# A change to a kernel

A Trainium2 kernel in raw Bass. Each change is traced through the code before it is run; then its result is given, and at the end why.

## The inputs

From the reference program:

~~~python
kernel_name = 'mk_adaln_attn_ffn_d1_seqx_r8_ec3b6a'
~~~

The reference program's inputs, by name, type and shape:

~~~text
x: float32 [8, 128, 256]
cond_2048: float32 [8, 256]
L0_cond_coupling: float32 [256, 256]
L0_cond_bias: float32 [256]
L0_attn_qkv: float32 [256, 768]
L0_attn_o_proj: float32 [256, 256]
L0_attn_gamma: float32 [256]
L0_attn_beta: float32 [256]
L0_cond2_Wq: float32 [16, 128, 8]
L0_cond2_Wk: float32 [16, 128, 8]
L0_cond2_Wv: float32 [16, 128, 8]
L0_cond2_Wo: float32 [128, 128]
L0_ffn_w_gate_up: float32 [2048, 256]
L0_ffn_w_down: float32 [256, 1024]
~~~

## The kernel

This version passes the check below. Parts that the changes do not touch are left out, as marked.

~~~python
from contextlib import ExitStack
import concourse.bass as bass
from concourse import mybir
P = 128
B, T, N = 8, 128, 256
NC = N // P
COLS = NC * B
TOK = B * T
HALF = 512
INTER = 1024
NJ = INTER // P
HEADS, DK = 16, 8
DT = 0.01
EPS_P = 0.08
ALPHA, BETA, CLAMP = 0.7, 0.8, 20.0
P_SHIFT = ALPHA / BETA
E2 = 0.5 * DT * EPS_P
LN_EPS = 1e-5
NEG = -1e30
MASKED = -3e38
GATE_UP_COLS = NC * 2 * INTER
W_COLS = GATE_UP_COLS + NJ * N
SPLIT_STEPS = 96
SPLIT_COLS = W_COLS // SPLIT_STEPS
STEP = [0.5 * DT, 0.5 * DT, DT, DT / 6.0]
LINEAR = [1.0 + 0.5 * DT, 0.5 * DT, DT, 1.0 / 3.0 + DT / 6.0]
CUBIC = [0.5 * DT / 3.0, 0.5 * DT / 3.0, DT / 3.0, DT / 18.0]
ALU = mybir.AluOpType
ACT = mybir.ActivationFunctionType
F32 = mybir.dt.float32
F16 = mybir.dt.float16
F32R = mybir.dt.float32r
U32 = mybir.dt.uint32
AX_X = mybir.AxisListType.X
EXPONENT = 0x7F800000
def fhn_attention_ffn(nc, x_feat, x_tok, cond_feat, cond_row, coupling_t, bias, wq_t, wk_t, wv_t,
                      wo, gamma, beta, wq2_t, wk2_t, wv2_t, wo2, w_gate_up_t, w_down_t, out):
    with ExitStack() as ctx:
        def sb(name, shape, dt=F32):
            return ctx.enter_context(nc.sbuf_tensor(name, shape, dt))
        def sem(name):
            return ctx.enter_context(nc.semaphore(name))
        psum = ctx.enter_context(nc.psum_tensor("psum", [P, 8, HALF], F32))
        qtok = sb("qtok", [P, B, N])
        xf = qtok[:, :, :].rearrange("p b n -> p (b n)").rearrange("p (t c) -> p t c", c=COLS)
        xt = sb("xt", [P, B, N])
        cf = sb("cf", [P, COLS])
        ct = sb("ct", [P, NC, N])
        bias_sb = sb("bias_sb", [P, NC])
# ... lines 50 to 63 left out
        ident = sb("ident", [P, P])
        causal = sb("causal", [P, T])
        cmax = sb("cmax", [P, 1])
        ones_row = sb("ones_row", [1, P])
        call = sb("call", [1, 1])
        cclip = sb("cclip", [1, 1])
        cpow = sb("cpow", [1, 2])
        cscale = sb("cscale", [P, 2])
        cscaled = sb("cscaled", [P, NC, N])
        c_hi = sb("c_hi", [P, NC, N], F16)
        c_lo = sb("c_lo", [P, NC, N], F16)
        gain = sb("gain", [P, 4])
        bias_d = sb("bias_d", [P, NC])
        drive = sb("drive", [P, T + 1, COLS])
        q = sb("q", [P, 4, COLS])
        q1 = sb("q1", [P, COLS])
        p1 = sb("p1", [P, COLS])
        p_sum1, p_sum2, p_sum3, p_next = [sb(n, [P, COLS]) for n in ("p_sum1", "p_sum2", "p_sum3", "p_next")]
        p2 = sb("p2", [P, COLS])
        p3 = sb("p3", [P, COLS])
        p4 = sb("p4", [P, COLS])
        rate = sb("rate", [P, 4, COLS])
        affine = sb("affine", [P, 4, COLS])
        drive_less_p = sb("drive_less_p", [P, COLS])
        square = sb("square", [P, 4, COLS])
        q_drive = sb("q_drive", [P, COLS])
        drive_now = sb("drive_now", [P, COLS])
        q_2drive = sb("q_2drive", [P, COLS])
        q_sum1 = sb("q_sum1", [P, COLS])
        q_sum2 = sb("q_sum2", [P, COLS])
        q_sum3 = sb("q_sum3", [P, COLS])
        poly = sb("poly", [P, 4, COLS])
        base = sb("base", [P, 4, COLS])
        th = psum[:, 2, 0:COLS]
        q_act = psum[:, 3, 0:COLS]
        coupling_sum = psum[:, :, :].rearrange("p (s b) n -> p s b n", s=2)
        th_hi = sb("th_hi", [P, COLS], F16)
        th_lo = sb("th_lo", [P, COLS], F16)
        trace = sb("trace", [P, T, COLS])
        xn = drive[:, 0:T, :].rearrange("p t c -> p (t c)").rearrange("p (b n) -> p b n", b=B)
# ... lines 104 to 106 left out
        resid = sb("resid", [P, B, N])
        stats = sb("stats", [P, B, 6])
# ... lines 109 to 136 left out
        ext2 = sb("ext2", [P, 2, NC, N])
        ht_hi = sb("ht_hi", [P, NC, TOK], F32R)
# ... lines 139 to 147 left out
        cond_in = sem("cond_in")
        bias_in = sem("bias_in")
        xf_in = sem("xf_in")
# ... lines 151 to 154 left out
        ffn_in = sem("ffn_in")
        zeroed = sem("zeroed")
        consts = sem("consts")
        cmax_done = sem("cmax_done")
        ones_done = sem("ones_done")
        cmax_row = sem("cmax_row")
        cpow_all = sem("cpow_all")
        cprep = sem("cprep")
        c_split = sem("c_split")
        bias_done = sem("bias_done")
        drive_done = sem("drive_done")
        gain_done = sem("gain_done")
        q_ready = [sem(f"q_ready{s}") for s in range(4)]
        act_ready = [q_ready[0]] + [sem(f"act_ready{s}") for s in range(1, 4)]
        clip_ready = sem("clip_ready")
        p_next_ready = sem("p_next_ready")
        hi_ready = [sem(f"hi_ready{s}") for s in range(4)]
        tanh_ready = [sem(f"tanh_ready{s}") for s in range(4)]
        lo_ready = [sem(f"lo_ready{s}") for s in range(4)]
        coupled = [sem(f"coupled{s}") for s in range(4)]
        square_ready = [sem(f"square_ready{s}") for s in range(4)]
        poly_ready = [sem(f"poly_ready{s}") for s in range(4)]
        base_ready = [sem(f"base_ready{s}") for s in range(4)]
        p_ready = [sem(f"p_ready{s}") for s in range(4)]
        drive_less_p_ready = sem("drive_less_p_ready")
        q_sum3_ready = sem("q_sum3_ready")
        q_drive_ready = sem("q_drive_ready")
        sums_ready = sem("sums_ready")
        drive_fed = sem("drive_fed")
        saved = sem("saved")
        w_hi_done = sem("w_hi_done")
# ... lines 186 to 243 left out
        def _(sp):
            sp.dma_start(ct[:, :, :], coupling_t).then_inc(ct_in, 16)
            sp.dma_start(cf[:, :], cond_feat).then_inc(cond_in, 16)
            sp.dma_start(bias_sb[:, :], bias).then_inc(bias_in, 16)
            sp.dma_start(xf[:, :, :], x_feat).then_inc(xf_in, 16)
            for dst, src in ((wqt, wq_t), (wkt, wk_t), (wvt, wv_t), (wo_sb, wo)):
                sp.dma_start(dst[:, :, :], src).then_inc(attn_in, 16)
            for dst, src in ((gam, gamma), (bet, beta)):
                sp.dma_start(dst[:, :], src).then_inc(attn_in, 16)
            sp.dma_start(wq2[:, :], wq2_t).then_inc(w2_in, 16)
            sp.dma_start(wk2[:, :], wk2_t).then_inc(w2_in, 16)
            sp.dma_start(wo2_sb[:, :], wo2).then_inc(w2_in, 16)
            for h in range(HEADS):
                sp.dma_start(wv2[h * DK:(h + 1) * DK, :], wv2_t).then_inc(w2_in, 16)
            sp.dma_start(hm[:, :, :].rearrange("p b n -> p (b n)"),
                         cond_row.partition_broadcast(P)).then_inc(hm_in, 16)
            sp.dma_start(xt[:, :, :], x_tok).then_inc(xt_in, 16)
            sp.dma_start(w_ffn[:, 0:GATE_UP_COLS].rearrange("p (k o) -> p k o", k=NC),
                         w_gate_up_t).then_inc(ffn_in, 16)
            sp.dma_start(w_ffn[:, GATE_UP_COLS:W_COLS].rearrange("p (j n) -> p j n", j=NJ),
                         w_down_t).then_inc(ffn_in, 16)
            for b in range(B):
                sp.wait_ge(y_done, b + 1)
                sp.dma_start(out[b, :, :], yout[:, b, :]).then_inc(out_done, 16)
            sp.wait_ge(out_done, 16 * B)
        @block.gpsimd
        def _(pool):
# ... lines 271 to 276 left out
            nc.gpsimd.affine_select(out=causal[:, :], in_=causal[:, :], compare_op=ALU.is_ge, fill=MASKED,
                                    base=0, pattern=[[-1, T]], channel_multiplier=1).then_inc(consts, 1)
            pool.sem_inc(saved, 1)
            nc.gpsimd.memset(drive[:, T, :], 0.0).then_inc(drive_done, 1)
            pool.wait_ge(drive_done, 3)
            nc.gpsimd.tensor_copy(drive_now[:, :], drive[:, 0, :]).then_inc(drive_fed, 1)
            def step(t, between):
                pool.wait_ge(clip_ready, t + 1)
                pool.wait_ge(drive_fed, t + 1)
                nc.gpsimd.tensor_tensor(q_drive[:, :], q1[:, :], drive_now[:, :], ALU.add).then_inc(q_drive_ready, 1)
                nc.gpsimd.tensor_tensor(q_sum1[:, :], drive_now[:, :], q1[:, :], ALU.subtract)
                pool.wait_ge(q_drive_ready, t + 1)
                nc.gpsimd.tensor_tensor(q_2drive[:, :], q_drive[:, :], drive_now[:, :],
                                        ALU.add).then_inc(sums_ready, 1)
                pool.wait_ge(sums_ready, t + 1)
                pool.wait_ge(drive_less_p_ready, t + 1)
                nc.gpsimd.tensor_copy(drive_now[:, :], drive[:, t + 1, :]).then_inc(drive_fed, 1)
                between(t)
                pool.wait_ge(clip_ready, t + 2)
                nc.gpsimd.tensor_copy(trace[:, t, :], q1[:, :]).then_inc(saved, 1)
            def split_weights(t):
                first = (t - (T - SPLIT_STEPS)) * SPLIT_COLS
                piece = slice(first, first + SPLIT_COLS)
                nc.gpsimd.tensor_copy(w_hi[:, piece], w_ffn[:, piece]).then_inc(w_hi_done, 1)
                pool.wait_ge(w_hi_done, t - (T - SPLIT_STEPS) + 1)
                nc.gpsimd.tensor_tensor(w_lo[:, piece], w_ffn[:, piece], w_hi[:, piece].bitcast(F32),
                                        ALU.subtract).then_inc(w_split, 1)
            for t in range(T - SPLIT_STEPS):
                step(t, lambda t: None)
            pool.wait_ge(ffn_in, 32)
            for t in range(T - SPLIT_STEPS, T):
                step(t, split_weights)
            pool.wait_ge(hm_in, 16)
            nc.gpsimd.tensor_scalar(km[:, :, :], hm[:, :, :], -1.0, 1.0, ALU.mult, ALU.add).then_inc(km_done, 1)
            pool.wait_ge(km_done, 1)
# ... lines 312 to 318 left out
        def _(act):
            act.wait_ge(xf_in, 16)
            act.wait_ge(bias_done, 2)
            for c in range(NC):
                nc.scalar.activation(drive[:, 0:T, c * B:(c + 1) * B], xf[:, :, c * B:(c + 1) * B],
                                     ACT.Identity, bias=bias_d[:, c:c + 1],
                                     scale=0.5 * DT).then_inc(drive_done, 1)
            for now in range(1, T + 1):
                for s in range(4):
                    act.wait_ge(act_ready[s], now)
                    state = q_act if s else q[:, 0, :]
                    nc.scalar.activation(th_hi[:, :], state, ACT.Tanh).then_inc(hi_ready[s], 1)
                    nc.scalar.activation(th, state, ACT.Tanh).then_inc(tanh_ready[s], 1)
                    if s:
                        nc.scalar.activation(square[:, s, :], state, ACT.Square,
                                             scale=CUBIC[s] ** 0.5).then_inc(square_ready[s], 1)
# ... lines 335 to 360 left out
            def values_out(i):
                act.wait_ge(vo_psum, 2 * i + 2)
                nc.scalar.activation(vo[:, 4 * i + 2:4 * i + 4, :].rearrange("p a n -> p (a n)"),
                                     psum[:, 5 + 2 * i, :], ACT.Copy).then_inc(vo_act, 1)
# ... lines 365 to 406 left out
        def _(dve):
# ... lines 408 to 412 left out
            nc.vector.tensor_scalar(bias_d[:, :], bias_sb[:, :], -P_SHIFT, 0.5 * DT, ALU.add,
                                    ALU.mult).then_inc(bias_done, 2)
            dve.wait_ge(cmax_row, 1)
            nc.vector.reduce_max(call[:, :], psum[0:1, 3, 0:P], AX_X).then_inc(cprep, 1)
            dve.wait_ge(cprep, 1)
            nc.vector.tensor_scalar(cclip[:, :], call[:, :], 2.0 ** -100, None, ALU.max).then_inc(cprep, 1)
            dve.wait_ge(cprep, 2)
            nc.vector.tensor_scalar(cpow[:, 0:1].bitcast(U32), cclip[:, :].bitcast(U32), EXPONENT, None,
                                    ALU.bitwise_and).then_inc(cprep, 1)
            nc.vector.tensor_scalar(cpow[:, 1:2].bitcast(U32), cclip[:, :].bitcast(U32), EXPONENT, EXPONENT,
                                    ALU.bitwise_and, ALU.bitwise_xor).then_inc(cprep, 1)
            dve.wait_ge(cpow_all, 1)
            nc.vector.tensor_copy(cscale[:, :], psum[:, 4, 0:2]).then_inc(cprep, 1)
            dve.wait_ge(cprep, 5)
            nc.vector.tensor_scalar(cscaled[:, :, :], ct[:, :, :], cscale[:, 1:2], 2.0 ** 12, ALU.mult,
                                    ALU.mult).then_inc(cprep, 1)
            for s in range(4):
                nc.vector.tensor_scalar(gain[:, s:s + 1], cscale[:, 0:1], STEP[s] * 2.0 ** -13, None,
                                        ALU.mult).then_inc(gain_done, 1)
            dve.wait_ge(cprep, 6)
            nc.vector.tensor_copy(c_hi[:, :, :], cscaled[:, :, :]).then_inc(cprep, 1)
            dve.wait_ge(cprep, 7)
            nc.vector.tensor_tensor(c_lo[:, :, :], cscaled[:, :, :], c_hi[:, :, :],
                                    ALU.subtract).then_inc(c_split, 1)
            dve.wait_ge(cond_in, 16)
            nc.vector.tensor_scalar(p1[:, :], cf[:, :], -P_SHIFT, None, ALU.add).then_inc(p_ready[0], 1)
            nc.vector.tensor_copy(q1[:, :], cf[:, :]).then_inc(clip_ready, 1)
            dve.sem_inc(p_next_ready, 1)
            nc.vector.tensor_copy(q[:, 0, :], cf[:, :]).then_inc(q_ready[0], 1)
            dve.wait_ge(gain_done, 4)
            dve.wait_ge(drive_fed, 1)
            def axpy(dst, a, scalar, b, op1=ALU.add):
                return stt(out=dst, in0=a, scalar=scalar, in1=b, op0=ALU.mult, op1=op1)
            def cubic(s, qs, now):
                dve.wait_ge(square_ready[s], now)
                stt(out=poly[:, s, :], in0=square[:, s, :], scalar=LINEAR[s], in1=qs, op0=ALU.subtract,
                    op1=ALU.mult).then_inc(poly_ready[s], 1)
            def split_tanh(s, now):
                dve.wait_ge(tanh_ready[s], now)
                nc.vector.tensor_tensor(th_lo[:, :], th, th_hi[:, :], ALU.subtract).then_inc(lo_ready[s], 1)
            def sum_base(s, linear, now):
                dve.wait_ge(poly_ready[s], now)
                axpy(base[:, s, :], linear, 1.0 / 3.0 if s == 3 else 1.0, poly[:, s, :],
                     ALU.subtract).then_inc(base_ready[s], 1)
            def add_coupling(s, now):
                dve.wait_ge(coupled[s], now)
                following = (s + 1) % 4
                copies = [(q[:, following, :], q_ready[following])]
                if following:
                    copies.insert(0, (q_act, act_ready[following]))
                for dst, ready in copies:
                    stt(out=dst.rearrange("p (c b) -> p c b", c=NC), in0=coupling_sum[:, s % 2, 0:NC, 0:B],
                        scalar=gain[:, s:s + 1], in1=base[:, s, :].rearrange("p (c b) -> p c b", c=NC),
                        op0=ALU.mult, op1=ALU.add).then_inc(ready, 1)
            for now, after in zip(range(1, T + 1), range(2, T + 2)):
                dve.wait_ge(p_ready[0], now)
                axpy(drive_less_p[:, :], p1[:, :], -0.5 * DT, drive_now[:, :]).then_inc(drive_less_p_ready, 1)
                dve.wait_ge(clip_ready, now)
                stt(out=square[:, 0, :], in0=q1[:, :], scalar=CUBIC[0], in1=q1[:, :], op0=ALU.mult,
                    op1=ALU.mult).then_inc(square_ready[0], 1)
                split_tanh(0, now)
                cubic(0, q1[:, :], now)
                axpy(rate[:, 0, :], p1[:, :], -BETA, q1[:, :])
                sum_base(0, drive_less_p[:, :], now)
                nc.vector.tensor_tensor(affine[:, 0, :], drive_less_p[:, :], q1[:, :], ALU.add)
                dve.wait_ge(base_ready[0], now)
                axpy(p2[:, :], rate[:, 0, :], E2, p1[:, :]).then_inc(p_ready[1], 1)
                add_coupling(0, now)
                dve.wait_ge(p_ready[1], now)
                axpy(affine[:, 1, :], rate[:, 0, :], -0.5 * DT * E2, affine[:, 0, :])
                dve.wait_ge(q_ready[1], now)
                axpy(rate[:, 1, :], p2[:, :], -BETA, q[:, 1, :])
                split_tanh(1, now)
                cubic(1, q[:, 1, :], now)
                axpy(p_sum1[:, :], rate[:, 0, :], DT * EPS_P / 6.0, p1[:, :])
                sum_base(1, affine[:, 1, :], now)
                dve.wait_ge(sums_ready, now)
                axpy(p3[:, :], rate[:, 1, :], E2, p1[:, :]).then_inc(p_ready[2], 1)
                dve.wait_ge(base_ready[1], now)
                nc.vector.tensor_tensor(q_sum2[:, :], q_sum1[:, :], q[:, 1, :], ALU.add)
                add_coupling(1, now)
                dve.wait_ge(p_ready[2], now)
                axpy(affine[:, 2, :], p3[:, :], -DT, q_2drive[:, :])
                dve.wait_ge(q_ready[2], now)
                axpy(rate[:, 2, :], p3[:, :], -BETA, q[:, 2, :])
                split_tanh(2, now)
                cubic(2, q[:, 2, :], now)
                dve.wait_ge(drive_fed, after)
                axpy(p_sum2[:, :], rate[:, 1, :], DT * EPS_P / 3.0, p_sum1[:, :])
                sum_base(2, affine[:, 2, :], now)
                axpy(p4[:, :], rate[:, 2, :], 2.0 * E2, p1[:, :]).then_inc(p_ready[3], 1)
                dve.wait_ge(base_ready[2], now)
                axpy(q_sum3[:, :], q[:, 2, :], 2.0, q_sum2[:, :]).then_inc(q_sum3_ready, 1)
                add_coupling(2, now)
                dve.wait_ge(q_sum3_ready, now)
                axpy(affine[:, 3, :], p4[:, :], -0.5 * DT, q_sum3[:, :])
                dve.wait_ge(q_ready[3], now)
                axpy(rate[:, 3, :], p4[:, :], -BETA, q[:, 3, :])
                split_tanh(3, now)
                cubic(3, q[:, 3, :], now)
                dve.wait_ge(saved, now)
                axpy(p_sum3[:, :], rate[:, 2, :], DT * EPS_P / 3.0, p_sum2[:, :])
                sum_base(3, affine[:, 3, :], now)
                dve.wait_ge(base_ready[3], now)
                axpy(p_next[:, :], rate[:, 3, :], DT * EPS_P / 6.0, p_sum3[:, :]).then_inc(p_next_ready, 1)
                add_coupling(3, now)
                dve.wait_ge(p_next_ready, after)
                nc.vector.tensor_scalar(p1[:, :], p_next[:, :], -CLAMP - P_SHIFT, CLAMP - P_SHIFT, ALU.max,
                                        ALU.min).then_inc(p_ready[0], 1)
                dve.wait_ge(q_ready[0], after)
                nc.vector.tensor_scalar(q1[:, :], q[:, 0, :], -CLAMP, CLAMP, ALU.max,
# ... lines 524 to 636 left out
        def _(pe):
# ... lines 638 to 640 left out
            nc.tensor.transpose(psum[0:1, 3, 0:P], cmax[:, :], ident[:, :]).then_inc(cmax_row, 1)
            pe.wait_ge(ones_done, 1)
            pe.wait_ge(cprep, 4)
            mm(psum[:, 4, 0:2], ones_row[:, :], cpow[:, :], start=True, stop=True).then_inc(cpow_all, 1)
            pe.wait_ge(c_split, 1)
            def couple(s, m, part, th_part, start, stop):
                for k in range(NC):
                    last = mm(coupling_sum[:, s % 2, m, 0:B], part[:, k, m * P:(m + 1) * P],
                              th_part[:, k * B:(k + 1) * B], start=(start and k == 0), stop=(stop and k == NC - 1))
                return last
            for now in range(1, T + 1):
                for s in range(4):
                    pe.wait_ge(hi_ready[s], now)
                    for m in range(NC):
                        couple(s, m, c_hi, th_hi, True, False)
                        couple(s, m, c_lo, th_hi, False, False)
                    pe.wait_ge(lo_ready[s], now)
                    for m in range(NC):
                        last = couple(s, m, c_hi, th_lo, False, True)
                    last.then_inc(coupled[s], 1)
            pe.wait_ge(saved, T + 1)
            pe.wait_ge(q_ready[0], T + 1)
# ... lines 663 to 824 left out
def kernel(x, cond_2048, L0_cond_coupling, L0_cond_bias, L0_attn_qkv, L0_attn_o_proj, L0_attn_gamma,
# ... lines 826 to 829 left out
    def chunks(a):
        a = np.asarray(a)
        a = a.reshape(a.shape[0] // P, P, *a.shape[1:])
        return np.ascontiguousarray(np.moveaxis(a, 0, 1))
# ... lines 834 to 857 left out
    args = [nc.dram_tensor(f"in_{k}", a.shape, mybir.dt.from_np(a.dtype), kind="ExternalInput").ap()
            for k, a in arrays.items()]
    out = nc.dram_tensor("out_y", (B, T, N), F32, kind="ExternalOutput").ap()
# ... lines 861 to 864 left out
~~~

## The check

Each version is built for the chip and then run in the instruction-level simulator with its race detector on. The run must end, and the outputs must be finite and agree with the reference within bounds. A version can fail by a data race, a semaphore race, a deadlock, NaN or inf, wrong values, a read of memory that it has not written, or a refusal by the build. The simulator fills memory that was never written with NaN and refuses most reads of bytes that still belong to an earlier tile.

## Change 1, to the kernel above

~~~diff
--- before.py
+++ after.py
@@ -25,6 +25,19 @@
 STEP = [0.5 * DT, 0.5 * DT, DT, DT / 6.0]
 LINEAR = [1.0 + 0.5 * DT, 0.5 * DT, DT, 1.0 / 3.0 + DT / 6.0]
 CUBIC = [0.5 * DT / 3.0, 0.5 * DT / 3.0, DT / 3.0, DT / 18.0]
+FIRST = 16
+P_OF_P = [1.0 - E2 * BETA, 1.0 - E2 * BETA + (E2 * BETA) ** 2,
+          1.0 - 2.0 * E2 * BETA * (1.0 - E2 * BETA + (E2 * BETA) ** 2)]
+P_SIXTH = DT * EPS_P / 6.0
+R2 = [-BETA * P_OF_P[0], -BETA * E2]
+R3 = [-BETA * P_OF_P[1], BETA * BETA * E2 * E2, -BETA * E2]
+R4 = [-BETA * P_OF_P[2], -2.0 * BETA ** 3 * E2 ** 3, 2.0 * BETA * BETA * E2 * E2, -2.0 * BETA * E2]
+NEXT_P = 1.0 + P_SIXTH * (-BETA + 2.0 * R2[0] + 2.0 * R3[0] + R4[0])
+NEXT_Q = [P_SIXTH * (1.0 + 2.0 * R2[1] + 2.0 * R3[1] + R4[1]), P_SIXTH * (2.0 + 2.0 * R3[2] + R4[2]),
+          P_SIXTH * (2.0 + R4[3]), P_SIXTH]
+UNITS = [1.0, -1.0, -E2, -2.0 * E2, 1.0 - P_OF_P[0], 1.0 - P_OF_P[1], 1.0 - P_OF_P[2],
+         E2 * E2 * BETA, 2.0 * E2 * E2 * BETA]
+PLUS, MINUS, Q_ONCE, Q_TWICE, P_BACK1, P_BACK2, P_BACK3, Q_BACK2, Q_BACK3 = range(len(UNITS))
 ALU = mybir.AluOpType
 ACT = mybir.ActivationFunctionType
 F32 = mybir.dt.float32
@@ -73,38 +86,39 @@
         c_hi = sb("c_hi", [P, NC, N], F16)
         c_lo = sb("c_lo", [P, NC, N], F16)
         gain = sb("gain", [P, 4])
+        unit = sb("unit", [P, len(UNITS)])
+        diag = sb("diag", [P, len(UNITS), P], F16)
         bias_d = sb("bias_d", [P, NC])
-        drive = sb("drive", [P, T + 1, COLS])
+        drive = sb("drive", [P, T, COLS])
+        d_hi = sb("d_hi", [P, T, COLS], F16)
         q = sb("q", [P, 4, COLS])
-        q1 = sb("q1", [P, COLS])
+        q_half = sb("q_half", [P, 3, COLS], F16)
         p1 = sb("p1", [P, COLS])
+        p_hi = sb("p_hi", [P, 2, COLS], F16)
+        p_lo = sb("p_lo", [P, 2, COLS], F16)
+        p_kept = sb("p_kept", [P, COLS])
         p_sum1, p_sum2, p_sum3, p_next = [sb(n, [P, COLS]) for n in ("p_sum1", "p_sum2", "p_sum3", "p_next")]
-        p2 = sb("p2", [P, COLS])
-        p3 = sb("p3", [P, COLS])
-        p4 = sb("p4", [P, COLS])
-        rate = sb("rate", [P, 4, COLS])
-        affine = sb("affine", [P, 4, COLS])
-        drive_less_p = sb("drive_less_p", [P, COLS])
         square = sb("square", [P, 4, COLS])
-        q_drive = sb("q_drive", [P, COLS])
-        drive_now = sb("drive_now", [P, COLS])
-        q_2drive = sb("q_2drive", [P, COLS])
         q_sum1 = sb("q_sum1", [P, COLS])
         q_sum2 = sb("q_sum2", [P, COLS])
-        q_sum3 = sb("q_sum3", [P, COLS])
+        back = sb("back", [P, COLS])
+        guess23 = sb("guess23", [P, COLS])
+        guess41 = sb("guess41", [P, COLS])
         poly = sb("poly", [P, 4, COLS])
         base = sb("base", [P, 4, COLS])
         th = psum[:, 2, 0:COLS]
         q_act = psum[:, 3, 0:COLS]
-        coupling_sum = psum[:, :, :].rearrange("p (s b) n -> p s b n", s=2)
-        th_hi = sb("th_hi", [P, COLS], F16)
+        summed = psum[:, :, 0:COLS].rearrange("p (s b) n -> p s b n", s=2)[:, :, 0, :]
+        hi23 = sb("hi23", [P, COLS], F16)
+        hi41 = sb("hi41", [P, COLS], F16)
         th_lo = sb("th_lo", [P, COLS], F16)
         trace = sb("trace", [P, T, COLS])
-        xn = drive[:, 0:T, :].rearrange("p t c -> p (t c)").rearrange("p (b n) -> p b n", b=B)
+        xn = drive[:, :, :].rearrange("p t c -> p (t c)").rearrange("p (b n) -> p b n", b=B)
         z = trace[:, :, :].rearrange("p t c -> p (t c)").rearrange("p (c n) -> p c n", c=NC)
         wqk = sb("wqk", [P, NC, N])
         wvo = sb("wvo", [P, NC, N])
         resid = sb("resid", [P, B, N])
+        x_step = resid[:, :, :].rearrange("p b n -> p (b n)").rearrange("p (t c) -> p t c", c=COLS)
         stats = sb("stats", [P, B, 6])
         mv = sb("mv", [P, B, 2])
         vare = sb("vare", [P, B])
@@ -135,6 +149,7 @@
         inv2 = sb("inv2", [P, B, NC])
         r2 = sb("r2", [P, B, NC])
         ext2 = sb("ext2", [P, 2, NC, N])
+        d_lo = ext2[:, :, :, :].rearrange("p i c n -> p (i c n)").bitcast(F16).rearrange("p (t c) -> p t c", c=COLS)
         ht_hi = sb("ht_hi", [P, NC, TOK], F32R)
         ht_lo = sb("ht_lo", [P, NC, TOK], F32R)
         hid_hi = sb("hid_hi", [P, 3, HALF], F32R)
@@ -162,26 +177,36 @@
         cprep = sem("cprep")
         c_split = sem("c_split")
         bias_done = sem("bias_done")
+        first_in = sem("first_in")
         drive_done = sem("drive_done")
+        rest_done = sem("rest_done")
+        d_ready = sem("d_ready")
+        x_step_ready = sem("x_step_ready")
         gain_done = sem("gain_done")
+        unit_done = sem("unit_done")
+        diag_first = sem("diag_first")
+        diag_done = sem("diag_done")
+        act_ready = [sem(f"act_ready{s}") for s in range(4)]
         q_ready = [sem(f"q_ready{s}") for s in range(4)]
-        act_ready = [q_ready[0]] + [sem(f"act_ready{s}") for s in range(1, 4)]
         clip_ready = sem("clip_ready")
-        p_next_ready = sem("p_next_ready")
-        hi_ready = [sem(f"hi_ready{s}") for s in range(4)]
+        hi23_ready = sem("hi23_ready")
+        hi41_ready = sem("hi41_ready")
+        guess23_ready = sem("guess23_ready")
+        guess41_ready = sem("guess41_ready")
         tanh_ready = [sem(f"tanh_ready{s}") for s in range(4)]
         lo_ready = [sem(f"lo_ready{s}") for s in range(4)]
         coupled = [sem(f"coupled{s}") for s in range(4)]
         square_ready = [sem(f"square_ready{s}") for s in range(4)]
+        half_ready = [sem(f"half_ready{s}") for s in range(3)]
         poly_ready = [sem(f"poly_ready{s}") for s in range(4)]
         base_ready = [sem(f"base_ready{s}") for s in range(4)]
-        p_ready = [sem(f"p_ready{s}") for s in range(4)]
-        drive_less_p_ready = sem("drive_less_p_ready")
-        q_sum3_ready = sem("q_sum3_ready")
-        q_drive_ready = sem("q_drive_ready")
+        p_sum_ready = [sem(f"p_sum_ready{s}") for s in range(4)]
+        p_ready = sem("p_ready")
+        p_hi_ready = sem("p_hi_ready")
+        p_lo_ready = sem("p_lo_ready")
+        p_kept_ready = sem("p_kept_ready")
         sums_ready = sem("sums_ready")
-        drive_fed = sem("drive_fed")
-        saved = sem("saved")
+        back_ready = sem("back_ready")
         w_hi_done = sem("w_hi_done")
         w_split = sem("w_split")
         folded = sem("folded")
@@ -245,7 +270,8 @@
             sp.dma_start(ct[:, :, :], coupling_t).then_inc(ct_in, 16)
             sp.dma_start(cf[:, :], cond_feat).then_inc(cond_in, 16)
             sp.dma_start(bias_sb[:, :], bias).then_inc(bias_in, 16)
-            sp.dma_start(xf[:, :, :], x_feat).then_inc(xf_in, 16)
+            sp.dma_start(xf[:, 0:FIRST, :], x_feat[:, 0:FIRST, :]).then_inc(first_in, 16)
+            sp.dma_start(xf[:, FIRST:T, :], x_feat[:, FIRST:T, :]).then_inc(xf_in, 16)
             for dst, src in ((wqt, wq_t), (wkt, wk_t), (wvt, wv_t), (wo_sb, wo)):
                 sp.dma_start(dst[:, :, :], src).then_inc(attn_in, 16)
             for dst, src in ((gam, gamma), (bet, beta)):
@@ -276,36 +302,32 @@
                                     base=0, pattern=[[-1, P]], channel_multiplier=1).then_inc(consts, 1)
             nc.gpsimd.affine_select(out=causal[:, :], in_=causal[:, :], compare_op=ALU.is_ge, fill=MASKED,
                                     base=0, pattern=[[-1, T]], channel_multiplier=1).then_inc(consts, 1)
-            pool.sem_inc(saved, 1)
-            nc.gpsimd.memset(drive[:, T, :], 0.0).then_inc(drive_done, 1)
-            pool.wait_ge(drive_done, 3)
-            nc.gpsimd.tensor_copy(drive_now[:, :], drive[:, 0, :]).then_inc(drive_fed, 1)
-            def step(t, between):
-                pool.wait_ge(clip_ready, t + 1)
-                pool.wait_ge(drive_fed, t + 1)
-                nc.gpsimd.tensor_tensor(q_drive[:, :], q1[:, :], drive_now[:, :], ALU.add).then_inc(q_drive_ready, 1)
-                nc.gpsimd.tensor_tensor(q_sum1[:, :], drive_now[:, :], q1[:, :], ALU.subtract)
-                pool.wait_ge(q_drive_ready, t + 1)
-                nc.gpsimd.tensor_tensor(q_2drive[:, :], q_drive[:, :], drive_now[:, :],
-                                        ALU.add).then_inc(sums_ready, 1)
-                pool.wait_ge(sums_ready, t + 1)
-                pool.wait_ge(drive_less_p_ready, t + 1)
-                nc.gpsimd.tensor_copy(drive_now[:, :], drive[:, t + 1, :]).then_inc(drive_fed, 1)
-                between(t)
-                pool.wait_ge(clip_ready, t + 2)
-                nc.gpsimd.tensor_copy(trace[:, t, :], q1[:, :]).then_inc(saved, 1)
-            def split_weights(t):
-                first = (t - (T - SPLIT_STEPS)) * SPLIT_COLS
-                piece = slice(first, first + SPLIT_COLS)
+            pool.wait_ge(drive_done, 4)
+            nc.gpsimd.tensor_tensor(d_lo[:, 0:FIRST, :], drive[:, 0:FIRST, :], d_hi[:, 0:FIRST, :],
+                                    ALU.subtract).then_inc(d_ready, 1)
+            pool.wait_ge(unit_done, len(UNITS))
+            for i in range(2, len(UNITS)):
+                nc.gpsimd.tensor_scalar(diag[:, i, :], ident[:, :], unit[:, i:i + 1], None,
+                                        ALU.mult).then_inc(diag_done, 1)
+            pool.wait_ge(xf_in, 16)
+            nc.gpsimd.tensor_tensor(x_step[:, 0:T - 1, :], xf[:, 1:T, :], xf[:, 0:T - 1, :],
+                                    ALU.subtract).then_inc(x_step_ready, 1)
+            for c in range(NC):
+                nc.gpsimd.tensor_scalar(drive[:, FIRST:T, c * B:(c + 1) * B], xf[:, FIRST:T, c * B:(c + 1) * B],
+                                        bias_d[:, c:c + 1], None, ALU.add).then_inc(rest_done, 1)
+            pool.wait_ge(rest_done, 2)
+            nc.gpsimd.tensor_copy(d_hi[:, FIRST:T, :], drive[:, FIRST:T, :]).then_inc(rest_done, 1)
+            pool.wait_ge(rest_done, 3)
+            nc.gpsimd.tensor_tensor(d_lo[:, FIRST:T, :], drive[:, FIRST:T, :], d_hi[:, FIRST:T, :],
+                                    ALU.subtract).then_inc(d_ready, 1)
+            pool.wait_ge(ffn_in, 32)
+            for i in range(SPLIT_STEPS):
+                pool.wait_ge(clip_ready, T - SPLIT_STEPS + i + 1)
+                piece = slice(i * SPLIT_COLS, (i + 1) * SPLIT_COLS)
                 nc.gpsimd.tensor_copy(w_hi[:, piece], w_ffn[:, piece]).then_inc(w_hi_done, 1)
-                pool.wait_ge(w_hi_done, t - (T - SPLIT_STEPS) + 1)
+                pool.wait_ge(w_hi_done, i + 1)
                 nc.gpsimd.tensor_tensor(w_lo[:, piece], w_ffn[:, piece], w_hi[:, piece].bitcast(F32),
                                         ALU.subtract).then_inc(w_split, 1)
-            for t in range(T - SPLIT_STEPS):
-                step(t, lambda t: None)
-            pool.wait_ge(ffn_in, 32)
-            for t in range(T - SPLIT_STEPS, T):
-                step(t, split_weights)
             pool.wait_ge(hm_in, 16)
             nc.gpsimd.tensor_scalar(km[:, :, :], hm[:, :, :], -1.0, 1.0, ALU.mult, ALU.add).then_inc(km_done, 1)
             pool.wait_ge(km_done, 1)
@@ -317,21 +339,53 @@
                                         qtok[:, 2 * i:2 * i + 2, :], ALU.add).then_inc(resid_done, 1)
         @block.scalar
         def _(act):
-            act.wait_ge(xf_in, 16)
+            act.wait_ge(cond_in, 16)
+            nc.scalar.activation(hi41[:, :], cf[:, :], ACT.Tanh).then_inc(hi41_ready, 1)
+            nc.scalar.activation(hi23[:, :], cf[:, :], ACT.Tanh).then_inc(hi23_ready, 1)
+            act.wait_ge(first_in, 16)
             act.wait_ge(bias_done, 2)
             for c in range(NC):
-                nc.scalar.activation(drive[:, 0:T, c * B:(c + 1) * B], xf[:, :, c * B:(c + 1) * B],
-                                     ACT.Identity, bias=bias_d[:, c:c + 1],
-                                     scale=0.5 * DT).then_inc(drive_done, 1)
+                cols = slice(c * B, (c + 1) * B)
+                nc.scalar.activation(d_hi[:, 0:FIRST, cols], xf[:, 0:FIRST, cols], ACT.Identity,
+                                     bias=bias_d[:, c:c + 1]).then_inc(drive_done, 1)
+                nc.scalar.activation(drive[:, 0:FIRST, cols], xf[:, 0:FIRST, cols], ACT.Identity,
+                                     bias=bias_d[:, c:c + 1]).then_inc(drive_done, 1)
+            def tanh(s, now):
+                act.wait_ge(act_ready[s], now)
+                nc.scalar.activation(th, q_act, ACT.Tanh).then_inc(tanh_ready[s], 1)
+            def squared(s, state, now):
+                nc.scalar.activation(square[:, s, :], state, ACT.Square,
+                                     scale=CUBIC[s] ** 0.5).then_inc(square_ready[s], 1)
+            def halved(s, state, now):
+                nc.scalar.activation(q_half[:, s, :], state, ACT.Copy).then_inc(half_ready[s], 1)
+            def kept_p(now):
+                act.wait_ge(p_ready, now)
+                nc.scalar.activation(p_hi[:, now % 2, :], p1[:, :], ACT.Copy).then_inc(p_hi_ready, 1)
+                nc.scalar.activation(p_kept[:, :], p1[:, :], ACT.Copy, scale=NEXT_P).then_inc(p_kept_ready, 1)
+            kept_p(1)
             for now in range(1, T + 1):
-                for s in range(4):
-                    act.wait_ge(act_ready[s], now)
-                    state = q_act if s else q[:, 0, :]
-                    nc.scalar.activation(th_hi[:, :], state, ACT.Tanh).then_inc(hi_ready[s], 1)
-                    nc.scalar.activation(th, state, ACT.Tanh).then_inc(tanh_ready[s], 1)
-                    if s:
-                        nc.scalar.activation(square[:, s, :], state, ACT.Square,
-                                             scale=CUBIC[s] ** 0.5).then_inc(square_ready[s], 1)
+                q1 = trace[:, now - 2, :] if now > 1 else cf[:, :]
+                tanh(0, now)
+                if now > 1:
+                    act.wait_ge(guess23_ready, now - 1)
+                    nc.scalar.activation(hi23[:, :], guess23[:, :], ACT.Tanh).then_inc(hi23_ready, 1)
+                act.wait_ge(clip_ready, now)
+                squared(0, q1, now)
+                halved(0, q1, now)
+                tanh(1, now)
+                squared(1, q_act, now)
+                act.wait_ge(q_ready[1], now)
+                halved(1, q[:, 1, :], now)
+                tanh(2, now)
+                squared(2, q_act, now)
+                act.wait_ge(guess41_ready, now)
+                nc.scalar.activation(hi41[:, :], guess41[:, :], ACT.Tanh).then_inc(hi41_ready, 1)
+                act.wait_ge(q_ready[2], now)
+                halved(2, q[:, 2, :], now)
+                tanh(3, now)
+                squared(3, q_act, now)
+                if now < T:
+                    kept_p(now + 1)
             nc.scalar.activation(sqrt_first[:, :], cscale[:, 0:1], ACT.Sqrt)
             for i in range(4):
                 act.wait_ge(tq_ready, i + 1)
@@ -410,117 +464,121 @@
             nc.vector.reduce_max(cmax[:, :], ct[:, :, :].rearrange("p c n -> p (c n)"), AX_X,
                                  apply_absolute_value=True).then_inc(cmax_done, 1)
             dve.wait_ge(bias_in, 16)
-            nc.vector.tensor_scalar(bias_d[:, :], bias_sb[:, :], -P_SHIFT, 0.5 * DT, ALU.add,
-                                    ALU.mult).then_inc(bias_done, 2)
+            nc.vector.tensor_scalar(bias_d[:, :], bias_sb[:, :], -P_SHIFT, None, ALU.add).then_inc(bias_done, 2)
+            dve.wait_ge(cond_in, 16)
+            nc.vector.tensor_copy(q_act, cf[:, :]).then_inc(act_ready[0], 1)
+            dve.sem_inc(clip_ready, 1)
+            nc.vector.tensor_scalar(p1[:, :], cf[:, :], -P_SHIFT, None, ALU.add).then_inc(p_ready, 1)
             dve.wait_ge(cmax_row, 1)
-            nc.vector.reduce_max(call[:, :], psum[0:1, 3, 0:P], AX_X).then_inc(cprep, 1)
+            nc.vector.reduce_max(call[:, :], psum[0:1, 6, 0:P], AX_X).then_inc(cprep, 1)
             dve.wait_ge(cprep, 1)
-            nc.vector.tensor_scalar(cclip[:, :], call[:, :], 2.0 ** -100, None, ALU.max).then_inc(cprep, 1)
+            nc.vector.tensor_scalar(cclip[:, :], call[:, :], 2.0 ** -13, None, ALU.max).then_inc(cprep, 1)
             dve.wait_ge(cprep, 2)
             nc.vector.tensor_scalar(cpow[:, 0:1].bitcast(U32), cclip[:, :].bitcast(U32), EXPONENT, None,
                                     ALU.bitwise_and).then_inc(cprep, 1)
             nc.vector.tensor_scalar(cpow[:, 1:2].bitcast(U32), cclip[:, :].bitcast(U32), EXPONENT, EXPONENT,
                                     ALU.bitwise_and, ALU.bitwise_xor).then_inc(cprep, 1)
             dve.wait_ge(cpow_all, 1)
-            nc.vector.tensor_copy(cscale[:, :], psum[:, 4, 0:2]).then_inc(cprep, 1)
+            nc.vector.tensor_copy(cscale[:, :], psum[:, 7, 0:2]).then_inc(cprep, 1)
             dve.wait_ge(cprep, 5)
-            nc.vector.tensor_scalar(cscaled[:, :, :], ct[:, :, :], cscale[:, 1:2], 2.0 ** 12, ALU.mult,
+            nc.vector.tensor_scalar(cscaled[:, :, :], ct[:, :, :], cscale[:, 1:2], None,
                                     ALU.mult).then_inc(cprep, 1)
-            for s in range(4):
-                nc.vector.tensor_scalar(gain[:, s:s + 1], cscale[:, 0:1], STEP[s] * 2.0 ** -13, None,
-                                        ALU.mult).then_inc(gain_done, 1)
+            for i, times in enumerate(UNITS):
+                nc.vector.tensor_scalar(unit[:, i:i + 1], cscale[:, 1:2], times, None, ALU.mult).then_inc(unit_done, 1)
             dve.wait_ge(cprep, 6)
             nc.vector.tensor_copy(c_hi[:, :, :], cscaled[:, :, :]).then_inc(cprep, 1)
+            dve.wait_ge(unit_done, 2)
+            dve.wait_ge(consts, 1)
+            for i in range(2):
+                nc.vector.tensor_scalar(diag[:, i, :], ident[:, :], unit[:, i:i + 1], None,
+                                        ALU.mult).then_inc(diag_first, 1)
             dve.wait_ge(cprep, 7)
             nc.vector.tensor_tensor(c_lo[:, :, :], cscaled[:, :, :], c_hi[:, :, :],
                                     ALU.subtract).then_inc(c_split, 1)
-            dve.wait_ge(cond_in, 16)
-            nc.vector.tensor_scalar(p1[:, :], cf[:, :], -P_SHIFT, None, ALU.add).then_inc(p_ready[0], 1)
-            nc.vector.tensor_copy(q1[:, :], cf[:, :]).then_inc(clip_ready, 1)
-            dve.sem_inc(p_next_ready, 1)
-            nc.vector.tensor_copy(q[:, 0, :], cf[:, :]).then_inc(q_ready[0], 1)
-            dve.wait_ge(gain_done, 4)
-            dve.wait_ge(drive_fed, 1)
+            for s in range(4):
+                nc.vector.tensor_scalar(gain[:, s:s + 1], cscale[:, 0:1], 0.5 * STEP[s], None,
+                                        ALU.mult).then_inc(gain_done, 1)
             def axpy(dst, a, scalar, b, op1=ALU.add):
                 return stt(out=dst, in0=a, scalar=scalar, in1=b, op0=ALU.mult, op1=op1)
-            def cubic(s, qs, now):
+            def low_tanh(s, hi, now):
+                dve.wait_ge(tanh_ready[s], now)
+                nc.vector.tensor_tensor(th_lo[:, :], th, hi[:, :], ALU.subtract).then_inc(lo_ready[s], 1)
+            def cubic(s, state, now):
                 dve.wait_ge(square_ready[s], now)
-                stt(out=poly[:, s, :], in0=square[:, s, :], scalar=LINEAR[s], in1=qs, op0=ALU.subtract,
+                stt(out=poly[:, s, :], in0=square[:, s, :], scalar=LINEAR[s], in1=state, op0=ALU.subtract,
                     op1=ALU.mult).then_inc(poly_ready[s], 1)
-            def split_tanh(s, now):
-                dve.wait_ge(tanh_ready[s], now)
-                nc.vector.tensor_tensor(th_lo[:, :], th, th_hi[:, :], ALU.subtract).then_inc(lo_ready[s], 1)
-            def sum_base(s, linear, now):
-                dve.wait_ge(poly_ready[s], now)
-                axpy(base[:, s, :], linear, 1.0 / 3.0 if s == 3 else 1.0, poly[:, s, :],
-                     ALU.subtract).then_inc(base_ready[s], 1)
-            def add_coupling(s, now):
-                dve.wait_ge(coupled[s], now)
-                following = (s + 1) % 4
-                copies = [(q[:, following, :], q_ready[following])]
-                if following:
-                    copies.insert(0, (q_act, act_ready[following]))
-                for dst, ready in copies:
-                    stt(out=dst.rearrange("p (c b) -> p c b", c=NC), in0=coupling_sum[:, s % 2, 0:NC, 0:B],
-                        scalar=gain[:, s:s + 1], in1=base[:, s, :].rearrange("p (c b) -> p c b", c=NC),
-                        op0=ALU.mult, op1=ALU.add).then_inc(ready, 1)
-            for now, after in zip(range(1, T + 1), range(2, T + 2)):
-                dve.wait_ge(p_ready[0], now)
-                axpy(drive_less_p[:, :], p1[:, :], -0.5 * DT, drive_now[:, :]).then_inc(drive_less_p_ready, 1)
+            def low_p(now):
+                dve.wait_ge(p_hi_ready, now)
+                nc.vector.tensor_tensor(p_lo[:, now % 2, :], p1[:, :], p_hi[:, now % 2, :],
+                                        ALU.subtract).then_inc(p_lo_ready, 1)
+            def combine(s, dst, ready):
+                rest = base[:, s, :] if s else poly[:, 0, :]
+                stt(out=dst, in0=summed[:, s % 2, :], scalar=gain[:, s:s + 1], in1=rest, op0=ALU.mult,
+                    op1=ALU.add if s else ALU.subtract).then_inc(ready, 1)
+            low_p(1)
+            for now in range(1, T + 1):
+                q1 = trace[:, now - 2, :] if now > 1 else cf[:, :]
+                q2, q3, q4 = [q[:, s, :] for s in (1, 2, 3)]
+                if now > 1:
+                    low_p(now)
+                low_tanh(0, hi41, now)
+                dve.wait_ge(p_kept_ready, now)
                 dve.wait_ge(clip_ready, now)
-                stt(out=square[:, 0, :], in0=q1[:, :], scalar=CUBIC[0], in1=q1[:, :], op0=ALU.mult,
-                    op1=ALU.mult).then_inc(square_ready[0], 1)
-                split_tanh(0, now)
-                cubic(0, q1[:, :], now)
-                axpy(rate[:, 0, :], p1[:, :], -BETA, q1[:, :])
-                sum_base(0, drive_less_p[:, :], now)
-                nc.vector.tensor_tensor(affine[:, 0, :], drive_less_p[:, :], q1[:, :], ALU.add)
-                dve.wait_ge(base_ready[0], now)
-                axpy(p2[:, :], rate[:, 0, :], E2, p1[:, :]).then_inc(p_ready[1], 1)
-                add_coupling(0, now)
-                dve.wait_ge(p_ready[1], now)
-                axpy(affine[:, 1, :], rate[:, 0, :], -0.5 * DT * E2, affine[:, 0, :])
-                dve.wait_ge(q_ready[1], now)
-                axpy(rate[:, 1, :], p2[:, :], -BETA, q[:, 1, :])
-                split_tanh(1, now)
-                cubic(1, q[:, 1, :], now)
-                axpy(p_sum1[:, :], rate[:, 0, :], DT * EPS_P / 6.0, p1[:, :])
-                sum_base(1, affine[:, 1, :], now)
-                dve.wait_ge(sums_ready, now)
-                axpy(p3[:, :], rate[:, 1, :], E2, p1[:, :]).then_inc(p_ready[2], 1)
+                axpy(p_sum1[:, :], q1, NEXT_Q[0], p_kept[:, :]).then_inc(p_sum_ready[0], 1)
+                if now == 1:
+                    dve.wait_ge(gain_done, 4)
+                cubic(0, q1, now)
+                dve.wait_ge(poly_ready[0], now)
+                dve.wait_ge(coupled[0], now)
+                combine(0, q_act, act_ready[1])
+                combine(0, q2, q_ready[1])
+                if now < T:
+                    if now == 1:
+                        dve.wait_ge(x_step_ready, 1)
+                    dve.wait_ge(q_ready[1], now)
+                    axpy(back[:, :], x_step[:, now - 1, :], 0.5 * DT, q2, ALU.subtract).then_inc(back_ready, 1)
+                low_tanh(1, hi23, now)
+                cubic(1, q2, now)
+                axpy(guess41[:, :], q2, 2.0, q1, ALU.subtract).then_inc(guess41_ready, 1)
+                nc.vector.tensor_tensor(q_sum1[:, :], q2, q1, ALU.subtract).then_inc(sums_ready, 1)
+                dve.wait_ge(poly_ready[1], now)
+                nc.vector.tensor_tensor(base[:, 1, :], q1, poly[:, 1, :], ALU.subtract).then_inc(base_ready[1], 1)
+                dve.wait_ge(p_sum_ready[0], now)
+                axpy(p_sum2[:, :], q2, NEXT_Q[1], p_sum1[:, :]).then_inc(p_sum_ready[1], 1)
                 dve.wait_ge(base_ready[1], now)
-                nc.vector.tensor_tensor(q_sum2[:, :], q_sum1[:, :], q[:, 1, :], ALU.add)
-                add_coupling(1, now)
-                dve.wait_ge(p_ready[2], now)
-                axpy(affine[:, 2, :], p3[:, :], -DT, q_2drive[:, :])
+                dve.wait_ge(coupled[1], now)
+                combine(1, q_act, act_ready[2])
+                combine(1, q3, q_ready[2])
                 dve.wait_ge(q_ready[2], now)
-                axpy(rate[:, 2, :], p3[:, :], -BETA, q[:, 2, :])
-                split_tanh(2, now)
-                cubic(2, q[:, 2, :], now)
-                dve.wait_ge(drive_fed, after)
-                axpy(p_sum2[:, :], rate[:, 1, :], DT * EPS_P / 3.0, p_sum1[:, :])
-                sum_base(2, affine[:, 2, :], now)
-                axpy(p4[:, :], rate[:, 2, :], 2.0 * E2, p1[:, :]).then_inc(p_ready[3], 1)
+                axpy(q_sum2[:, :], q3, 2.0, q_sum1[:, :]).then_inc(sums_ready, 1)
+                low_tanh(2, hi23, now)
+                cubic(2, q3, now)
+                axpy(p_sum3[:, :], q3, NEXT_Q[2], p_sum2[:, :]).then_inc(p_sum_ready[2], 1)
+                dve.wait_ge(poly_ready[2], now)
+                nc.vector.tensor_tensor(base[:, 2, :], q1, poly[:, 2, :], ALU.subtract).then_inc(base_ready[2], 1)
                 dve.wait_ge(base_ready[2], now)
-                axpy(q_sum3[:, :], q[:, 2, :], 2.0, q_sum2[:, :]).then_inc(q_sum3_ready, 1)
-                add_coupling(2, now)
-                dve.wait_ge(q_sum3_ready, now)
-                axpy(affine[:, 3, :], p4[:, :], -0.5 * DT, q_sum3[:, :])
+                dve.wait_ge(coupled[2], now)
+                combine(2, q_act, act_ready[3])
+                combine(2, q4, q_ready[3])
+                dve.wait_ge(p_sum_ready[2], now)
                 dve.wait_ge(q_ready[3], now)
-                axpy(rate[:, 3, :], p4[:, :], -BETA, q[:, 3, :])
-                split_tanh(3, now)
-                cubic(3, q[:, 3, :], now)
-                dve.wait_ge(saved, now)
-                axpy(p_sum3[:, :], rate[:, 2, :], DT * EPS_P / 3.0, p_sum2[:, :])
-                sum_base(3, affine[:, 3, :], now)
+                axpy(p_next[:, :], q4, NEXT_Q[3], p_sum3[:, :]).then_inc(p_sum_ready[3], 1)
+                low_tanh(3, hi41, now)
+                cubic(3, q4, now)
+                dve.wait_ge(p_sum_ready[3], now)
+                nc.vector.tensor_scalar(p1[:, :], p_next[:, :], -CLAMP - P_SHIFT, CLAMP - P_SHIFT, ALU.max,
+                                        ALU.min).then_inc(p_ready, 1)
+                dve.wait_ge(sums_ready, 2 * now)
+                dve.wait_ge(poly_ready[3], now)
+                axpy(base[:, 3, :], q_sum2[:, :], 1.0 / 3.0, poly[:, 3, :], ALU.subtract).then_inc(base_ready[3], 1)
+                if now < T:
+                    axpy(guess23[:, :], q4, 2.0, back[:, :]).then_inc(guess23_ready, 1)
                 dve.wait_ge(base_ready[3], now)
-                axpy(p_next[:, :], rate[:, 3, :], DT * EPS_P / 6.0, p_sum3[:, :]).then_inc(p_next_ready, 1)
-                add_coupling(3, now)
-                dve.wait_ge(p_next_ready, after)
-                nc.vector.tensor_scalar(p1[:, :], p_next[:, :], -CLAMP - P_SHIFT, CLAMP - P_SHIFT, ALU.max,
-                                        ALU.min).then_inc(p_ready[0], 1)
-                dve.wait_ge(q_ready[0], after)
-                nc.vector.tensor_scalar(q1[:, :], q[:, 0, :], -CLAMP, CLAMP, ALU.max,
+                dve.wait_ge(coupled[3], now)
+                combine(3, q_act, act_ready[0])
+                combine(3, q[:, 0, :], q_ready[0])
+                dve.wait_ge(q_ready[0], now)
+                nc.vector.tensor_scalar(trace[:, now - 1, :], q[:, 0, :], -CLAMP, CLAMP, ALU.max,
                                         ALU.min).then_inc(clip_ready, 1)
             for b in range(B):
                 dve.wait_ge(tq_copied, b // 2 + 1)
@@ -638,28 +696,62 @@
             mm = nc.tensor.matmul
             pe.wait_ge(consts, 1)
             pe.wait_ge(cmax_done, 1)
-            nc.tensor.transpose(psum[0:1, 3, 0:P], cmax[:, :], ident[:, :]).then_inc(cmax_row, 1)
+            nc.tensor.transpose(psum[0:1, 6, 0:P], cmax[:, :], ident[:, :]).then_inc(cmax_row, 1)
             pe.wait_ge(ones_done, 1)
             pe.wait_ge(cprep, 4)
-            mm(psum[:, 4, 0:2], ones_row[:, :], cpow[:, :], start=True, stop=True).then_inc(cpow_all, 1)
+            mm(psum[:, 7, 0:2], ones_row[:, :], cpow[:, :], start=True, stop=True).then_inc(cpow_all, 1)
             pe.wait_ge(c_split, 1)
-            def couple(s, m, part, th_part, start, stop):
-                for k in range(NC):
-                    last = mm(coupling_sum[:, s % 2, m, 0:B], part[:, k, m * P:(m + 1) * P],
-                              th_part[:, k * B:(k + 1) * B], start=(start and k == 0), stop=(stop and k == NC - 1))
-                return last
+            def product(s, m, k, part, moving, stop=False):
+                return mm(summed[:, s % 2, m * B:(m + 1) * B], part[:, k, m * P:(m + 1) * P],
+                          moving[:, k * B:(k + 1) * B], start=False, stop=stop)
+            def add(s, which, moving, start=False):
+                mm(summed[:, s % 2, :], diag[:, which, :], moving, start=start, stop=False)
             for now in range(1, T + 1):
+                t = now - 1
+                ph, pl = p_hi[:, now % 2, :], p_lo[:, now % 2, :]
                 for s in range(4):
-                    pe.wait_ge(hi_ready[s], now)
-                    for m in range(NC):
-                        couple(s, m, c_hi, th_hi, True, False)
-                        couple(s, m, c_lo, th_hi, False, False)
+                    if s == 0:
+                        if now == 1:
+                            pe.wait_ge(diag_first, 2)
+                            pe.wait_ge(d_ready, 1)
+                        elif t == FIRST:
+                            pe.wait_ge(d_ready, 2)
+                    add(s, PLUS, d_hi[:, t, :], start=True)
+                    add(s, PLUS, d_lo[:, t, :])
+                    if s == 1:
+                        pe.wait_ge(half_ready[0], now)
+                        if now == 1:
+                            pe.wait_ge(diag_done, len(UNITS) - 2)
+                        add(s, Q_ONCE, q_half[:, 0, :])
+                        add(s, P_BACK1, ph)
+                    elif s == 2:
+                        pe.wait_ge(half_ready[1], now)
+                        add(s, Q_ONCE, q_half[:, 1, :])
+                        add(s, P_BACK2, ph)
+                        add(s, Q_BACK2, q_half[:, 0, :])
+                    elif s == 3:
+                        pe.wait_ge(half_ready[2], now)
+                        add(s, Q_TWICE, q_half[:, 2, :])
+                        add(s, P_BACK3, ph)
+                        add(s, Q_BACK3, q_half[:, 1, :])
+                    if s == 0:
+                        pe.wait_ge(p_lo_ready, now)
+                    add(s, MINUS, ph)
+                    add(s, MINUS, pl)
+                    hi = hi23 if s in (1, 2) else hi41
+                    if s == 1:
+                        pe.wait_ge(hi23_ready, now)
+                    elif s == 3 or now == 1:
+                        pe.wait_ge(hi41_ready, now + (s == 3))
+                    for m in (1, 0):
+                        for part, k in ((c_lo, 1), (c_lo, 0), (c_hi, 1), (c_hi, 0)):
+                            product(s, m, k, part, hi)
                     pe.wait_ge(lo_ready[s], now)
-                    for m in range(NC):
-                        last = couple(s, m, c_hi, th_lo, False, True)
-                    last.then_inc(coupled[s], 1)
-            pe.wait_ge(saved, T + 1)
-            pe.wait_ge(q_ready[0], T + 1)
+                    product(s, 0, 0, c_hi, th_lo)
+                    product(s, 0, 1, c_hi, th_lo)
+                    product(s, 1, 0, c_hi, th_lo)
+                    product(s, 1, 1, c_hi, th_lo, True).then_inc(coupled[s], 1)
+            pe.wait_ge(clip_ready, T + 1)
             for b in range(B):
                 for c in range(NC):
                     last = nc.tensor.transpose(psum[:, b // 2, (b % 2) * N + c * P:(b % 2) * N + (c + 1) * P],
~~~

### Trace

1. The hunks, in order.
- Constants: `FIRST`, the p polynomial coefficients and nine `UNITS`.
- Buffers: `unit`, `diag`, `d_hi`, `q_half`, double `p_hi`/`p_lo`, `p_kept`, `back`, `guess23`, `guess41`, `hi23` and `hi41` are added. `q1`, `rate` and `affine` go. `summed` is columns 0:16 of banks 0 and 4. `x_step` aliases `resid`.
- `d_lo` aliases `ext2`.
- Semaphores: new ones for the guesses, halves, p and sums; `saved` and `drive_fed` go.
- SP: `x_feat` is loaded in two parts.
- Pool: builds `d_lo`, `diag`, `x_step` and the rest of `drive`; splits the weights.
- ACT: tanh, squares, halves, guesses and `kept_p`.
- DVE: setup with banks 6 and 7, and a new step loop.
- PE: drive, p and q terms go through diagonal matmuls into banks 0 and 4.

2. Alias sizes. `x_step` needs T*COLS = 128*16 = 2048 floats, and `resid` has 8*256 = 2048. `d_lo` needs 2048 halves, and `ext2` has 2*2*256 = 1024 floats, which is 2048 halves. Later writers of `ext2` and `resid` are partly left out. Both views fit.

3. Does every input part arrive before it is read? ACT waits `first_in` 16 and `bias_done` 2 and gives four `drive_done` increments. Pool waits 4, then writes `d_lo[:, 0:16]`. Its `x_step` reads rows 0:128 of `xf` after `xf_in` 16, and the first rows are covered through `drive_done`. Rows 16:128 go through `rest_done` 2 and 3, then `d_ready` 2. PE waits `d_ready` 1 at now=1 and 2 at t=16. Closed.

4. Setup counts. `cprep` runs 1 (max), 2 (clip), 3 and 4 (powers), 5 (copy), 6 (scaled), 7 (`c_hi`). The waits 1, 2, 4, 5, 6 and 7 match. Pool makes diagonals 2 to 8, seven increments, and PE waits `len(UNITS) - 2` = 7. DVE makes 0 and 1, and PE waits `diag_first` 2. Pool's read of `ident` follows `unit_done` 9, which depends on PE's `consts` wait. The setup results sit in banks 6 and 7, clear of `q_act` in bank 3.

5. Scale arithmetic. `cpow` holds biased exponents e and 255-e, whose values multiply to 2. `cscaled` is c times the second, and `gain` is `0.5 * STEP[s]` times the first, so the product is STEP*c. The drive enters by PLUS at the same unit, giving STEP*d with unscaled `drive`. p2 = P_OF_P[0]*p1 + E2*q1, and the terms MINUS, P_BACK1 and Q_ONCE form -p2. For s=2, -p3 = -P_OF_P[1]*p1 - E2*q2 + E2*E2*BETA*q1, as Q_BACK2 gives. The last combination is (q2 - q1 + 2*q3 + q4)/3, with q4 coming through `LINEAR[3]`. The floor 2**-13 keeps the second power at or below 2**14, inside fp16. The values are sound.

6. Do PE and DVE meet in bank 0 or 4? At s=0 PE fills bank 0 and DVE reads it in both `combine(0, ...)`. PE returns to bank 0 at s=2, after waiting `lo_ready[1]`, which `low_tanh(1, ...)` increments; that instruction follows both combines on DVE. For bank 4, `combine(3)` precedes the next step's `low_tanh(0)`, which PE waits for before s=1. The last trip holds alike. Each group opens with `start=True` over all 16 columns, so the later `start=False` products accumulate.

7. `th` and `q_act`. ACT overwrites `th` only after `act_ready[s+1]`, whose producer waited `coupled[s]`, and PE's last products waited `lo_ready[s]`. DVE overwrites `q_act` after `square_ready[s]` for s=1 to 3, and for s=0 after `tanh_ready[0]`. No crossing is left.

8. Guesses. `hi41_ready` is 1 at entry; ACT adds one per step, and PE waits `now + (s == 3)`, so 1 and 2 at now=1 and 129 at now=128. `hi23_ready` is 1 at entry and gets one more for each now>1; PE waits now. DVE gives `guess23_ready` for now<128 and ACT waits now-1 = 127 at the end. `hi41` is rewritten after `guess41_ready`, which follows `combine(0)` and so PE's s=0 reads. No cycle: `halved(2)` needs `q_ready[2]`, which DVE gives before it needs anything of s=3.

9. p buffers. `kept_p(now+1)` writes half (now+1)%2, whose PE readers of step now-1 finished before `coupled[3]` of that step. `p1` is rewritten after DVE waited `p_kept_ready` for the step. `p_ready` reaches 129 with ACT waiting at most 128. Ordered.

10. Same-engine reads on DVE. The Trainium skill's VectorE page says its drain does not make a same-engine read-after-write safe, so each needs an ordering event. `q_sum1` is covered by `base_ready[1]`; `p_sum1` by `p_sum_ready[0]`; `p_sum2` by the later `q_ready[2]`; `q3` by `q_ready[2]`; `q4` by `q_ready[3]`; `q_sum2` by `sums_ready` 2*now; `trace` by `clip_ready`. For `q2` the wait is this:
`if now < T:` ... `dve.wait_ge(q_ready[1], now)`.
At now=1 and now=64 it runs before `back`. At now=128 the whole block is skipped.

11. What orders `q2` at now=128? `combine(0, q2, q_ready[1])` writes `q[:, 1, :]`. Next, `low_tanh(1, hi23, now)` waits `tanh_ready[1]` 128, and `cubic(1, q2, now)` waits `square_ready[1]` 128, then reads `q[:, 1, :]` as `in1`. Could those ACT increments imply that `q2` was finished? ACT runs `tanh(1, now)` on `act_ready[1]` 128, given by `combine(0, q_act, act_ready[1])`, the instruction before the `q2` one. `squared(1, q_act, now)` follows at once, and `act.wait_ge(q_ready[1], now)` comes only after it. Neither chain includes completion of the `q2` write. PE's chain is not waited on before the read either. The subsequent `guess41` and `q_sum1` also read `q2` before any new wait.

12. Does the intervening `low_tanh(1)` help? The skill reports that one intervening op removed the stale read in its measurement, which supports the silicon values but supplies no semaphore ordering. Step 6's use of later completions does not apply, because nothing at or after the `q2` write is waited on. The earlier form had an unconditional `dve.wait_ge(q_ready[1], now)` before reading `q[:, 1, :]`. The pair is unordered in the last trip.

13. Tail. PE's `clip_ready` T+1 = 129 is reached: 1 from `sem_inc` plus 128. Pool's last weight wait is 32+95+1 = 128. Nothing there hangs.

14. Weighing: synchronisation, values and counts close elsewhere. The one fault is the read of `q2` in `cubic(1)` at step 128, missing its wait on every schedule. The forecast is a data race on `q[:, 1, :]` in SBUF, reported in the last step. The uncertainty is whether the detector takes the intervening vector instruction as enough.

Verdict before the run: it fails with a data race (chance of passing: 23 in 100).

### Result

The version failed with a data race.

~~~text
RaceCondition: Single-core race (core 0)
READ(q) without proper synchronization with prior op WRITE(q) which is DVE instruction #3970, but this READ is only synchronized with DVE instructions through #3969.
Prior Instruction I-11707 : DVE TensorScalarPtr out=[dt.float32@q_set+16:[[64, 128], [1, 16]]] in=[dt.float32@psum_set:[[4096, 128], [1, 16]], dt.float32@gain_set:[[4, 128], [1, 1]], dt.float32@poly_set:[[64, 128], [1, 16]]] op0=AluOpType.mult reverse0=False op1=AluOpType.subtract reverse1=False apply_transpose=False is_tensor_scalar_addr=False is_scalar_tensor_tensor=True is_tensor_tensor_scan=False negate_second_output=False  update:S[q_ready1]++1
Current Instruction I-11711 : DVE TensorScalarPtr wait:S[square_ready1]>=128 out=[dt.float32@poly_set+16:[[64, 128], [1, 16]]] in=[dt.float32@square_set+16:[[64, 128], [1, 16]], 0.005, dt.float32@q_set+16:[[64, 128], [1, 16]]] op0=AluOpType.subtract reverse0=False op1=AluOpType.mult reverse1=False apply_transpose=False is_tensor_scalar_addr=False is_scalar_tensor_tensor=True is_tensor_tensor_scan=False negate_second_output=False  update:S[poly_ready1]++1
~~~

## Trying a fix

Steps 10 and 11 found it: I-11707 is `combine(0, q2, q_ready[1])` at `now` = 128 (DVE #3970), and I-11711 is `cubic(1, q2, now)`, covered only through #3969. The `q_ready[1]` wait belongs outside `if now < T:`, before every reader of `q2`.

~~~diff
--- before.py
+++ after.py
@@ -533,8 +533,8 @@
                 combine(0, q_act, act_ready[1])
                 combine(0, q2, q_ready[1])
+                dve.wait_ge(q_ready[1], now)
                 if now < T:
                     if now == 1:
                         dve.wait_ge(x_step_ready, 1)
-                    dve.wait_ge(q_ready[1], now)
                     axpy(back[:, :], x_step[:, now - 1, :], 0.5 * DT, q2, ALU.subtract).then_inc(back_ready, 1)
                 low_tanh(1, hi23, now)
~~~

`q_ready[1]` gets one increment per step from the DVE instruction just before the wait, so 128 is reached in the last step and nothing can block there. All readers of `q2` then follow its write. At step 1 only the order of two waits changes. The remaining risk is a fault after the step loop, in the partly unprinted tail that reuses `ext2`, `resid` and the PSUM banks, which this race could have hidden. Chance of passing: 85 in 100.

The patched version passed the check.

The pass confirms that the moved wait closes the reported pair and that no second fault shows in the simulator; the patched version was not run on a chip. The patch orders the pair with a real wait and keeps the whole change. At step 128 it also makes `low_tanh(1, hi23, now)`, which does not read `q2`, come after that wait. By the same reasoning an `else` branch holding the same wait, or a last-step wait just before `cubic(1, q2, now)`, would also serve; neither was run.

## Why change 1 failed

The rule that decides the case, from the run's message and the VectorE page, is that a VectorE read after a VectorE write needs a semaphore wait that covers the write, by its own increment or by that of a later compute instruction of that engine, directly or through another engine that waited for it, or an explicit drain; program order is not enough. Before the change an unconditional `dve.wait_ge(q_ready[1], now)` stood ahead of the readers of `q[:, 1, :]` in every step, the last included.

On a chip this pair would likely read correctly. The same page measured that one intervening DVE op removes the stale read, and `low_tanh(1, hi23, now)` intervenes. The checker does not count that. This is not run on a chip.

The trace in hindsight. The forecast was right, and steps 10 and 11 decided it. Step 12 and the doubt in step 14, whether the detector accepts the intervening vector instruction as enough, are settled: it does not. Step 2 touched left-out later writers of `ext2` and `resid` and left them open. Step 14 names only the read in `cubic(1)`; the reads of `q2` for `guess41` and `q_sum1`, which step 11 lists, lacked the same wait.

To carry over. When a semaphore wait moves inside a condition that skips some trips, list every later same-engine reader of that buffer outside the condition. For each remaining wait, trace whether its increment depends on the buffer's own write or a later compute instruction or drain of that engine, or only on an instruction before the write, as here on the twin.
